# A change to a kernel

A Trainium2 kernel in raw Bass. Each change is traced through the code before it is run; then its result is given, and at the end why.

## The inputs

From the reference program:

~~~python
kernel_name = 'mk_conv_seq_d2_conv_nchw192_r2_618e9b'
~~~

The reference program's inputs, by name, type and shape:

~~~text
x: float32 [4, 96, 32, 32]
L0_conv_gamma: float32 [96]
L0_conv_beta: float32 [96]
L0_conv_W_in: float32 [96, 384]
L0_conv_conv_w: float32 [192, 4]
L0_conv_conv_b: float32 [192]
L0_conv_W_xproj: float32 [192, 38]
L0_conv_W_dt: float32 [6, 192]
L0_conv_b_dt: float32 [192]
L0_conv_A_log: float32 [192, 16]
L0_conv_D: float32 [192]
L0_conv_W_out: float32 [192, 96]
L1_conv_bn_gamma: float32 [96]
L1_conv_bn_beta: float32 [96]
L1_conv_qkv_w: float32 [288, 96]
L1_conv_qkv_b: float32 [288]
L1_conv_dm_w: float32 [49, 32, 7, 7]
L1_conv_dm_b: float32 [49]
L1_conv_rel_bias: float32 [49, 6]
L1_conv_proj_w: float32 [96, 96]
L1_conv_proj_b: float32 [96]
L1_conv_c1_w: float32 [384, 96]
L1_conv_c1_b: float32 [384]
L1_conv_c2_w: float32 [96, 384]
L1_conv_c2_b: float32 [96]
~~~

## The kernel

This version passes the check below. Parts that the changes do not touch are left out, as marked.

~~~python
from contextlib import ExitStack
import concourse.bass as bass
from concourse import mybir
import numpy as np
F32 = mybir.dt.float32
BF16 = mybir.dt.bfloat16
ALU = mybir.AluOpType
ACT = mybir.ActivationFunctionType
AX = mybir.AxisListType
B, C, H, W = 4, 96, 32, 32
L = H * W
HALF = L // 2
E_IN, N_ST, RANK, TAPS = 192, 16, 6, 4
# ... lines 14 to 18 left out
ROWS = 3 * 2 * N_ST + RANK
LOADS = [4, 7, 12, 8]
HEADS, HD, WIN = 6, 16, 7
# ... lines 22 to 28 stand in the diff
HH = HP // 2
# ... lines 30 to 41 stand in the diff
    return ap if direction == 0 else ap[:, ::-1]
def cols(th, n=HALF):
    return slice(th * n, (th + 1) * n)
TILE_ORDER = [("L", 0, 0), ("L", 1, 0), ("H", 0, 0), ("L", 0, 1), ("L", 1, 1), ("H", 0, 1),
              ("L", 2, 0), ("H", 1, 0), ("L", 3, 0), ("L", 2, 1), ("H", 1, 1), ("L", 3, 1)]
# ... lines 47 to 73 left out
DONE_AT = {p[1:]: p[0] + STEPS.get(p[1], 1) for p in PLAN}
# ... lines 75 to 79 left out
def tile_rows(t, b):
    return slice(0, E_LO) if TILE_ORDER[t][0] == "L" else slice(E_HI * (b % 2), E_HI * (b % 2) + E_HI)
def seq_slot(b, d):
    return 2 * (b % 2) + d
def tile_seqs(t):
    kind, i, d = TILE_ORDER[t]
# ... lines 86 to 92 stand in the diff
        def ps(name, shape):
            return ctx.enter_context(nc.psum_tensor(name, shape, F32))
        def sem(name):
            return ctx.enter_context(nc.semaphore(name))
# ... lines 97 to 99 left out
        w_dt = sb("w_dt", [ROWS, E_IN])
        w_out = sb("w_out", [128, 2, C])
# ... lines 102 to 107 stand in the diff
        xn = sb("xn", [C, B, PAD + L + PAD])
        var = sb("var", [C, L])
        t3, t4 = sb("t3", [128, L]), sb("t4", [128, L])
        conv_w_rows = t3[0:C, 0:TAPS * E_IN].rearrange("p (j e) -> p j e", j=TAPS)
        w_in = t3[0:C, TAPS * E_IN:(TAPS + 1) * E_IN]
# ... lines 113 to 128 left out
        loaded = [sem(f"loaded{i}") for i in range(4)]
# ... lines 130 to 144 left out
        soft_act = sem("soft_act")
        soft = sem("soft")
# ... lines 147 to 152 left out
        bu_done = sem("bu_done")
# ... lines 154 to 159 left out
        def J(*job):
            return JOBS.index(job) + 1
        def bank(*job):
            return f_ps[:, J(*job) % 2, :]
        def left(eng, n):
            same = [j for j in JOBS[:n] if (j[0] == "out") == (JOBS[n - 1][0] == "out")]
            eng.wait_ge(left_dve if JOBS[n - 1][0] == "out" else left_act, len(same))
# ... lines 167 to 171 left out
        def _(sp):
# ... lines 173 to 191 left out
            for group, done in zip(groups, loaded):
                for dst, src in group:
                    sp.dma_start(dst, src).then_inc(done, 16)
            for k in range(UNITS):
                tile, n = divmod(k, N_ST)
                if n == 0:
                    for b, d in tile_seqs(tile):
                        sp.wait_ge(c_stored[seq_slot(b, d)], 16 * (b // 2 + 1))
                if k >= C_RING:
                    sp.wait_ge(hc_done, k - C_RING + 1)
                kind, i, d = TILE_ORDER[tile]
# ... lines 203 to 213 left out
        def _(pe):
# ... lines 215 to 227 left out
            def conv_job(tile, th, j):
                kind, i, d = TILE_ORDER[tile]
                s = (2 * PAD - j if d else j) + th * HALF
                out = bank("conv", tile, th)
                if j == 0:
                    free(J("conv", tile, th))
                    pe.wait_ge(normalised, (i if kind == "L" else 2 * i + 1) + 1)
# ... lines 235 to 243 left out
            def xp_job(b, d, th, part):
                out = bank("xp", b, d, th)[0:ROWS, :]
                low, high = tile_of("L", b, d), tile_of("H", b // 2, d)
                if part == 0:
                    free(J("xp", b, d, th))
                    pe.wait_ge(xr_ready, CONVS.index(low) + 1)
                    pe.matmul(out, w_x[:, 0, :], xr_of(low)[:, cols(th)], start=True, stop=False)
                else:
                    pe.wait_ge(xr_ready, CONVS.index(high) + 1)
# ... lines 253 to 296 left out
            def spread_b(k):
# ... lines 298 to 300 left out
                if n == 0:
                    for s in tile_seqs(tile):
                        pe.wait_ge(st_done, SEQS.index(s) + 1)
# ... lines 304 to 330 left out
            pe.wait_ge(loaded[0], 16 * LOADS[0])
            for name, b in FIRST[0:4]:
                if name == "cen" and b == 1:
                    pe.wait_ge(loaded[1], 16 * LOADS[1])
# ... lines 335 to 341 left out
            pe.wait_ge(loaded[2], 16 * LOADS[2])
# ... lines 343 to 352 left out
            pe.wait_ge(loaded[3], 16 * LOADS[3])
# ... lines 354 to 363 left out
        def _(act):
            def leave(job, out, src, func=ACT.Identity, **kw):
                act.wait_ge(job_done, J(*job))
                nc.scalar.activation(out, src, func, **kw).then_inc(left_act, 1)
            def xi(b, s):
                return xn[:, b, PAD + s.start:PAD + s.stop]
            def center_left(b, th):
# ... lines 371 to 376 left out
                nc.scalar.activation(var[:, cols(th)], xi(b, cols(th)), ACT.Square).then_inc(squared, 1)
# ... lines 378 to 382 left out
            def affine(b):
                act.wait_ge(scaled, b + 1)
                nc.scalar.activation(xi(b, cols(0, L)), xi(b, cols(0, L)), ACT.Identity, scale=norm[:, 0:1],
                                     bias=norm[:, 1:2]).then_inc(normalised, 1)
            def conv_left(tile, th):
# ... lines 388 to 397 left out
                leave(("conv", tile, th), xr_of(tile)[:, cols(th)], bank("conv", tile, th),
                      bias=conv_b[:, kind_of(tile):kind_of(tile) + 1])
# ... lines 400 to 402 left out
            def xp_left(b, d, th):
                slot = seq_slot(b, d)
                if b >= 2 and th == 0:
                    act.wait_ge(c_stored[slot], 16)
                    act.wait_ge(st_done, SEQS.index((b - 2, d)) + 1)
                    act.wait_ge(job_done, J("dt", tile_of("H", 0, d), 1))
                leave(("xp", b, d, th), dbc[:, slot, cols(th)], bank("xp", b, d, th)[0:ROWS, :], ACT.Copy)
                if th == 1:
                    left(act, J("xp", b, d, 1))
                    act.dma_start(c_d[2 * b + d], dbc[N_ST:2 * N_ST, slot, :]).then_inc(c_stored[slot], 16)
                    if b >= 2:
                        act.wait_ge(spread, N_ST * (tile_of("H", 0, d) + 1))
# ... lines 415 to 421 left out
                nc.scalar.activation(mid[0:32, :], dbc[0:32, slot, :], ACT.Copy).then_inc(st_mid, 1)
            def dt_left(tile, th):
# ... lines 424 to 430 stand in the diff
                nc.scalar.activation(dt[:, tile % 2, cols(th)], bank("dt", tile, th), ACT.Relu,
                                     bias=b_dt[:, kind:kind + 1])
                nc.scalar.activation(t3[:, cols(th)], bank("dt", tile, th), ACT.Abs, bias=b_dt[:, kind:kind + 1])\
                    .then_inc(left_act, 1)
# ... lines 435 to 442 stand in the diff
                leave(("z", g, th), z[:, cols(th)], bank("z", g, th))
                if th == 1:
                    left(act, J("z", g, 1))
                    nc.scalar.activation(z[:, :], z[:, :], ACT.Silu).then_inc(z_ready, 1)
            def front(k):
                for at, name, *job in PLAN:
                    done = DONE_AT[(name, *job)]
# ... lines 450 to 467 left out
                    if done == k and name == "z":
                        z_left(*job)
            def decay(k):
                if k >= UNITS:
# ... lines 472 to 478 stand in the diff
                                     scale=a_neg[:, kind_of(tile), n:n + 1]).then_inc(exp_done, 1)
            def copy_y(k):
                tile, n = divmod(k - SUM_LAG, N_ST)
                if n == 0 and 0 < tile <= N_TILES and TILE_ORDER[tile - 1][2] == 0:
                    g = 3 * ((tile - 1) // 6) + (tile - 1) % 3
                    act.wait_ge(summed, N_ST * tile)
                    if g >= 3:
                        for b, _ in tile_seqs(group_tiles(g - 3)[0]):
                            act.wait_ge(job_done, J("out", g - 3, b, 1))
                    nc.scalar.activation(y[:, g % 3, :], y_ps[:, :], ACT.Copy).then_inc(y_copied, 1)
            act.wait_ge(loaded[0], 16 * LOADS[0])
# ... lines 490 to 501 left out
            act.wait_ge(loaded[2], 16 * LOADS[2])
# ... lines 503 to 527 left out
        def scale_norm(engine, eng, b):
            eng.wait_ge(inverse, b + 1)
            engine.tensor_tensor(xn[:, b, PAD:PAD + L], xn[:, b, PAD:PAD + L], var[:, :], ALU.mult)\
                .then_inc(scaled, 1)
        def rest(engine, eng, i):
            b, d = SEQS[i]
            slot = seq_slot(b, d)
            eng.wait_ge(st_high, i + 1)
            eng.wait_ge(c_stored[slot], 16 * (b // 2 + 1))
            engine.tensor_tensor(dbc[0:96, slot, :], dbc[0:96, slot, :], st[:, slot, :], ALU.subtract)\
                .then_inc(st_rest, 1)
        def lowest(engine, eng, i):
            slot = seq_slot(*SEQS[i])
# ... lines 541 to 569 stand in the diff
                    done = DONE_AT[(name, *job)]
                    if name == "xp" and job[2] == 1:
                        if done + 1 == k:
                            rest(nc.gpsimd, pool, SEQS.index(tuple(job[0:2])))
# ... lines 574 to 581 stand in the diff
                            soft_more(nc.gpsimd, pool, job[0])
                        if done + 4 == k:
                            soft_sum(nc.gpsimd, pool, job[0])
                        if done + 5 == k:
# ... lines 586 to 601 left out
        def _(dve):
            def add_out(g, b, th):
                dve.wait_ge(job_done, J("out", g, b, th))
# ... lines 605 to 607 left out
            def gate(g):
                f, r = group_tiles(g)
                kind = kind_of(f)
                dve.wait_ge(summed, N_ST * (r + 1))
                dve.wait_ge(skip_sum, g + 1)
                nc.vector.scalar_tensor_tensor(out=y_ps[:, :], in0=xr_of(f), scalar=d_skip[:, kind:kind + 1],
                                               in1=y_ps[:, :], op0=ALU.mult, op1=ALU.add).then_inc(y_skip, 1)
                dve.wait_ge(y_skip, g + 1)
                dve.wait_ge(z_ready, g + 1)
                nc.vector.tensor_tensor(y[:, g % 3, :], y_ps[:, :], z[:, :], ALU.mult).then_inc(gated, 1)
# ... lines 618 to 624 stand in the diff
            def scan(k):
                d = TILE_ORDER[k // N_ST][2]
                dve.wait_ge(exp_done, k + 1)
                dve.wait_ge(bu_done, k + 1)
                if k >= H_RING:
                    dve.wait_ge(hc_done, k - H_RING + 1)
                nc.vector.tensor_tensor_scan(
                    scan_order(h[:, k % H_RING, :], d), scan_order(a[:, k % A_RING, :], d),
                    scan_order(bu[:, k % 2, :], d), 0.0, ALU.mult, ALU.add).then_inc(scanned, 1)
            def front(k):
                for at, name, *job in PLAN:
                    if name == "out" and at == k:
                        add_out(*job)
                tile, n = divmod(k - SUM_LAG + 1, N_ST)
                if n == 0 and 0 < tile <= N_TILES and TILE_ORDER[tile - 1][2] == 1:
                    gate(3 * ((tile - 1) // 6) + (tile - 1) % 3)
# ... lines 641 to 646 stand in the diff
                j = slice(2 * part, 2 * part + 2)
                nc.vector.tensor_tensor(w_taps[:, j, :], conv_w_rows[:, j, :],
# ... lines 649 to 652 left out
            dve.wait_ge(loaded[2], 16 * LOADS[2])
            nc.vector.tensor_copy(pick[:, :, :], pick_f.unsqueeze(2).broadcast_to([ROWS - RANK, N_ST, 128]))\
                .then_inc(set_up, 1)
# ... lines 656 to 662 stand in the diff
            dt_times_x(nc.vector, dve, 0)
            lowest(nc.vector, dve, 0)
            dve.wait_ge(loaded[3], 16 * LOADS[3])
            for k in range(UNITS):
# ... lines 667 to 677 stand in the diff
            return ctx.enter_context(nc.sbuf_tensor(name, shape, dt))
        def ps(name, shape):
            return ctx.enter_context(nc.psum_tensor(name, shape, F32))
        def sem(name):
            return ctx.enter_context(nc.semaphore(name))
        qkv_w = sb("qkv_w", [C, 3 * C])
        qkv_s = sb("qkv_s", [C, 3 * C])
        qkv_b = sb("qkv_b", [128, 3])
# ... lines 686 to 692 stand in the diff
        w_odd = sb("w_odd", [128, WIN, 64])
        w_both = sb("w_both", [128, WIN, 64])
        eye = sb("eye", [128, 128])
        rel = sb("rel", [128, HEADS // 2])
        dm_b = sb("dm_b", [128, 1])
        proj_w, proj_b = sb("proj_w", [C, C]), sb("proj_b", [C, 1])
# ... lines 699 to 713 stand in the diff
        up = sb("up", [128, 3, L])
        sc_ps = ps("sc_ps", [128, 2, HALF])
        e_ps = ps("e_ps", [128, 2 * HALF])
        acc_ps = ps("acc_ps", [128, 2 * HALF])
        g_ps = ps("g_ps", [128, G_BANKS, HALF])
        mx = e_ps[:, 2 * HALF - W:]
        acc_v = acc_ps.rearrange("p (k c x) -> p k c x", k=2, x=W)
        loaded = [sem(f"l1_loaded{i}") for i in range(3)]
        padded = sem("padded")
        zeroed = sem("zeroed")
        bn_step = sem("bn_step")
# ... lines 725 to 733 left out
        dif_in = [sem(f"dif_in{i}") for i in range(2)]
# ... lines 735 to 741 stand in the diff
        soft = sem("soft")
# ... lines 743 to 748 left out
        o_stored = sem("o_stored")
        o_in = sem("o_in")
        out_s = sem("out_stored")
# ... lines 752 to 760 left out
        def job_list():
            seq = [("bias", 0), ("qkv", 0, 0), ("qkv", 0, 1), ("bias", 1), ("qkv", 0, 2), ("qkv", 0, 3), ("bias", 2),
                   ("qkv", 0, 4), ("qkv", 0, 5)]
            seq += [("qkv", b, i) for b in range(1, B) for i in range(6)]
            seq += [("mlp", b, i) for b in range(B) for i in range(10)]
            return {name: n + 1 for n, name in enumerate(seq)}
# ... lines 767 to 772 stand in the diff
        def load_odd(eng, image):
            b, hd = divmod(image, HEADS)
            p, slot = image // 2, image % X4_RING
            eng.wait_ge(odd_stored[hd // 4], 16 * (b + 1))
            src = qk_d[image, 0, 0]
            eng.dma_start(x4[:, slot, 0, :, :].rearrange("p y x -> p (y x)"),
                          bass.AP(src.tensor, src.offset, [[HP, 4], [3 * HH * HP, 2 * HD], [1, H // 2 * HP]]))\
                .then_inc(odd_in[p % 2], 16)
        def load_dif(eng, image):
            b, hd = divmod(image, HEADS)
            p, slot = image // 2, image % X4_RING
            eng.wait_ge(dif_stored[hd // 4], 16 * (b + 1))
            for plane, taps in ((1, 4), (2, 3)):
                src = qk_d[image, 0, plane]
                eng.dma_start(x4[0:32 * taps, slot, plane, :, :].rearrange("p y x -> p (y x)"),
                              bass.AP(src.tensor, src.offset, [[HP, taps], [3 * HH * HP, 2 * HD], [1, H // 2 * HP]]))\
                    .then_inc(dif_in[p % 2], 16)
        @block.sync
        def _(sp):
# ... lines 792 to 802 left out
            def store_odd(b, m):
                heads = (4, 2)[m]
                left(sp, ("qkv", b, 2 * m + 1))
                sp.dma_start(qk_d[HEADS * b + 4 * m:HEADS * b + 4 * m + heads, :, 0].rearrange("i c n -> (i c) n"),
                             qk[0:32 * heads, m, 0, :, :].rearrange("p y x -> p (y x)"))\
                    .then_inc(odd_stored[m], 16)
            def store_dif(b, m):
                heads = (4, 2)[m]
                sp.wait_ge(differed, 2 * (2 * b + m) + 2)
                sp.dma_start(qk_d[HEADS * b + 4 * m:HEADS * b + 4 * m + heads, :, 1:].rearrange("i c s n -> (i c) s n"),
                             qk[0:32 * heads, m, 2:4, :, :].rearrange("p s y x -> p s (y x)"))\
# ... lines 814 to 822 stand in the diff
                    sp.wait_ge(pp, pp_before(j - 1))
# ... lines 824 to 849 stand in the diff
            with nc.allow_non_contiguous_dma(reason="small weights"):
                for dst, src in first:
                    sp.dma_start(dst, src).then_inc(loaded[0], 16)
                sp.wait_ge(padded, 1)
                for dst, src in second:
                    sp.dma_start(dst, src).then_inc(loaded[1], 16)
# ... lines 856 to 874 stand in the diff
                    store_dif(b, m)
                store_v(b)
                if b < 3:
                    load_tile(b - 1)
            for j in range(TILES):
                store_o(j)
                if j + 2 < TILES:
                    load_tile(j + 2)
# ... lines 883 to 893 stand in the diff
                if job > G_BANKS:
                    left(pe, list(JOB)[job - G_BANKS - 1])
            def bank(job):
                return g_ps[:, job % G_BANKS, :]
            def bias(m):
# ... lines 899 to 928 left out
            def mlp(b, i):
                n = JOB["mlp", b, i]
                free(n)
                if i < 2:
                    if i == 0:
                        pe.wait_ge(o_in, 16 * (b + 1))
                    pe.matmul(bank(n)[0:C, :], proj_w[:, :], o[:, cols(i)], start=True, stop=True)\
                        .then_inc(job_done, 1)
# ... lines 937 to 943 stand in the diff
                    left(pe, ("mlp", b, 4 + 3 * th))
                    for m in range(3):
                        mm = pe.matmul(bank(n)[0:C, :], c2_w[:, m, :], up[:, m, cols(th)], start=(m == 0),
                                       stop=(m == 2))
                    mm.then_inc(job_done, 1)
            pe.wait_ge(loaded[0], 16 * L1_LOADS[0])
            pe.wait_ge(bn_step, BN_DONE)
# ... lines 951 to 954 left out
            pe.wait_ge(loaded[1], 16 * L1_LOADS[1])
            pe.wait_ge(w_ready, 1)
            for p in range(PAIRS):
                score(p)
# ... lines 959 to 966 stand in the diff
        def _(act):
            def qkv(b, i):
# ... lines 969 to 972 left out
                src = g_ps[0:rows, n % G_BANKS, :]
                if m < 2:
# ... lines 975 to 977 left out
                    at0 = qk[0:rows, m, 0, 8 * th + 1, R:R + W]
                    dst = bass.AP(at0.tensor, at0.offset, [list(at0.ap[0]), [HH * HP + HP, 2], [HP, 8], [1, W]])
# ... lines 980 to 987 stand in the diff
            def store_scores(p):
                if p == 0:
                    act.wait_ge(rel_ready, 1)
                for q, plane in enumerate((2, 0, 1)):
                    act.wait_ge(scored, 3 * p + q + 1)
                    if p >= 2 and q == 0:
                        act.wait_ge(sc_stored[p % 2], 32 * (p // 2))
                    if q == 0:
                        nc.scalar.activation(sc[:, p % 2, plane, :], sc_ps[:, (3 * p + q) % 2, :], ACT.Identity,
                                             bias=rel[:, p % 3:p % 3 + 1]).then_inc(sc_out, 1)
# ... lines 998 to 1007 stand in the diff
                for i in range(2):
                    load_dif(act, 2 * p + i)
            def exps(j):
                act.wait_ge(less, j + 1)
                nc.scalar.activation(at[:, j % 2], at[:, j % 2], ACT.Exp).then_inc(exped, 1)
                act.wait_ge(exped, j + 1)
                if j:
                    act.wait_ge(pv, row_start(j - 1, DVE_ROWS[j - 1] - 1) + 1)
                nc.scalar.activation(e_rows(0, DVE_ROWS[j]), at[:, j % 2, 0:WIN * DVE_ROWS[j], :], ACT.Copy)\
                    .then_inc(e_copied, 1)
            def mlp(b):
                for i in range(2, 8):
                    n = JOB["mlp", b, i]
                    m, th = (i - 2) % 3, (i - 2) // 3
                    act.wait_ge(job_done, n)
                    nc.scalar.activation(up[:, m, cols(th)], g_ps[:, n % G_BANKS, :], ACT.Gelu,
                                         bias=c1_b[:, m:m + 1]).then_inc(left_act, 1)
            act.wait_ge(bn_step, BN_VAR)
            nc.scalar.activation(bn_scale[:, :], bn_mv[:, 1:2], ACT.Sqrt, bias=bn[:, 2:3]).then_inc(bn_step, 1)
            act.wait_ge(zeroed, 1)
            for m in range(3):
                act.wait_ge(left_dve, m + 1)
                if m == 2:
# ... lines 1031 to 1041 stand in the diff
                    load_x4(p + 2)
# ... lines 1043 to 1057 stand in the diff
        def _(pool):
            def fold(base, first):
                for n, (lo, hi) in enumerate((((0, 3), (4, 7)), ((0, 2), (2, 4)))):
                    pool.wait_ge(pp, base + n)
                    nc.gpsimd.tensor_tensor(prod_p[:, lo[0]:lo[1]], prod_p[:, lo[0]:lo[1]], prod_p[:, hi[0]:hi[1]],
                                            ALU.add).then_inc(pp, 1)
                pool.wait_ge(pp, base + 2)
                if first:
                    nc.gpsimd.tensor_tensor(acc_p[:, :, :], prod_p[:, 0], prod_p[:, 1], ALU.add).then_inc(pp, 1)
                    return
                nc.gpsimd.tensor_tensor(prod_p[:, 0], prod_p[:, 0], prod_p[:, 1], ALU.add).then_inc(pp, 1)
                pool.wait_ge(pp, base + 3)
# ... lines 1070 to 1080 stand in the diff
                        pool.wait_ge(normed, j)
                    if base:
                        pool.wait_ge(pp, base)
                    product(nc.gpsimd, j, dy, 0, WIN, at[:, j % 2, WIN * dy:WIN * dy + WIN, :],
                            prod_p[:, :, :, :]).then_inc(pp, 1)
                    fold(base + 1, n == 0)
        @block.vector
        def _(dve):
            nc.vector.memset(w_even[:, :, :], 0.0)
            nc.vector.memset(w_odd[:, :, :], 0.0)
# ... lines 1091 to 1099 stand in the diff
            dve.wait_ge(loaded[0], 16 * L1_LOADS[0])
            dve.wait_ge(bn_step, BN_VAR + 2)
            nc.vector.tensor_tensor(bn_scale[:, :], bn_scale[:, :], bn[:, 0:1], ALU.mult).then_inc(bn_step, 1)
            dve.wait_ge(bn_step, BN_VAR + 3)
            nc.vector.tensor_tensor(bn_shift[:, :], bn_mv[:, 0:1], bn_scale[:, :], ALU.mult).then_inc(bn_step, 1)
            dve.wait_ge(bn_step, BN_VAR + 4)
            nc.vector.tensor_tensor(bn_shift[:, :], bn[:, 1:2], bn_shift[:, :], ALU.subtract).then_inc(bn_step, 1)
            nc.vector.tensor_scalar(qkv_s[:, :], qkv_w[:, :], bn_scale[:, 0:1], None, ALU.mult).then_inc(bn_step, 1)
            def bias(m):
                rows, n = (128, 64, C)[m], JOB["bias", m]
                dve.wait_ge(job_done, n)
                nc.vector.scalar_tensor_tensor(out=qkv_bias[0:rows, m:m + 1], in0=g_ps[0:rows, n % G_BANKS, 0:1],
                                               scalar=qkv_b[0:rows, m:m + 1], in1=qkv_scale[0:rows, m:m + 1],
                                               op0=ALU.add, op1=ALU.mult).then_inc(left_dve, 1)
            def differences(b, m):
                rows = (128, 64)[m]
                odd, even = qk[0:rows, m, 0], qk[0:rows, m, 1]
                left(dve, ("qkv", b, 2 * m + 1))
                if b:
                    dve.wait_ge(dif_stored[m], 16 * b)
                nc.vector.tensor_tensor(qk[0:rows, m, 2], even, odd, ALU.subtract).then_inc(differed, 1)
                nc.vector.tensor_tensor(qk[0:rows, m, 3, 0:HH - 1], even[:, 1:], odd[:, 0:HH - 1], ALU.subtract)\
                    .then_inc(differed, 1)
            def mlp_out(b, i):
                n = JOB["mlp", b, i]
                bias = proj_b if i < 2 else c2_b
# ... lines 1126 to 1136 stand in the diff
                    .then_inc(soft, 1)
                dve.wait_ge(soft, 3 * j + 1)
                nc.vector.tensor_tensor(at[:, j % 2], at[:, j % 2], mx.unsqueeze(1).broadcast_to([128, K2, W]),
                                        ALU.subtract).then_inc(less, 1)
            def row(j, dy):
# ... lines 1142 to 1145 left out
                if dy == 0:
                    product(nc.vector, j, dy, 0, 2, e, acc_v).then_inc(pv, 1)
                    product(nc.vector, j, dy, 2, WIN, e, prod_v[:, 2:]).then_inc(pv, 1)
                    n = 2
                else:
                    product(nc.vector, j, dy, 0, WIN, e, prod_v[:, :, :, :]).then_inc(pv, 1)
                    n = 1
                for k in range(2 * n - 2, WIN - 1, 2):
                    dve.wait_ge(pv, base + n)
                    nc.vector.tensor_tensor(acc_v, acc_v, prod_v[:, k:k + 2], ALU.add).then_inc(pv, 1)
                    n += 1
                dve.wait_ge(pv, base + n)
                nc.vector.tensor_tensor(acc_v[:, 0], acc_v[:, 0], prod_v[:, WIN - 1], ALU.add).then_inc(pv, 1)
            def tile(j):
                dve.wait_ge(exped, j + 1)
                nc.vector.tensor_reduce(den[:, 0, :], at[:, j % 2].rearrange("p k x -> p x k"), AX.X, ALU.add)\
# ... lines 1162 to 1168 stand in the diff
                        maximum(j + 1)
                    for m, i in DVE_MLP.get((j, dy), ()):
# ... lines 1171 to 1176 stand in the diff
                nc.vector.tensor_tensor(acc_p[:, :, :], acc_p[:, :, :], acc_v[:, 1], ALU.add).then_inc(pv, 1)
                dve.wait_ge(pv, base + 1)
                nc.vector.tensor_tensor(acc_v[:, 0], acc_v[:, 0], acc_p[:, :, :], ALU.add).then_inc(pv, 1)
# ... lines 1180 to 1186 stand in the diff
            bias(0)
            dve.wait_ge(zeroed, 1)
            differences(0, 0)
            bias(1)
            bias(2)
            dve.wait_ge(loaded[1], 16 * L1_LOADS[1])
            nc.vector.tensor_tensor(w_both[:, :, :], w_even[:, :, :], w_odd[:, :, :], ALU.add).then_inc(w_ready, 1)
            nc.vector.tensor_scalar(rel[:, :], rel[:, :], dm_b[:, 0:1], None, ALU.add).then_inc(rel_ready, 1)
            differences(0, 1)
            for b in range(1, B - 1):
                for m in range(2):
                    differences(b, m)
            maximum(0)
            for m in range(2):
                differences(B - 1, m)
            for j in range(TILES):
                tile(j)
# ... lines 1204 to 1216 stand in the diff
    q_scale[:, 0:2] = np.tile(np.repeat([HD ** -0.5, 1.0], HD), 4)[:, None]
    return {"center": center, "ident": np.eye(128), "pick": np.tile(np.eye(2 * N_ST, N_ST), (3, 1)),
# ... lines 1219 to 1251 left out
~~~

## The check

Each version is built for the chip and then run in the instruction-level simulator with its race detector on. The run must end, and the outputs must be finite and agree with the reference within bounds. A version can fail by a data race, a semaphore race, a deadlock, NaN or inf, wrong values, a read of memory that it has not written, or a refusal by the build. The simulator fills memory that was never written with NaN and refuses most reads of bytes that still belong to an earlier tile. The race detector takes semaphore waits and drains, with what follows from them, as order. Queue order serves between TensorE's matmuls and transposes, except in the row-tile case below; on another engine it does not order a compute instruction's write after an earlier compute instruction's read, whatever the distance. It also counts as data races, when nothing orders them, two engines on one PSUM bank and 32-partition quadrant, reads included; two matmuls from different row tiles of one tiling mode into one bank and quadrant; and two Pool instructions in which different Q7 cores both read or both write the same 16 partitions, the cores being counted from each operand's start partition. A wait on an engine's compute instruction covers its earlier compute instructions. Most reads of SBUF or PSUM bytes last written under another tensor's name are refused, padding included.

## Change 1, to the kernel above

~~~diff
--- before.py
+++ after.py
@@ -22,7 +22,6 @@
 K2 = WIN * WIN
 R = WIN // 2
 HP = H + 2 * R
-V_ROW = HD * HP
 IMAGES = B * HEADS
 PAIRS = IMAGES // 2
 TILES = IMAGES // 4
@@ -30,12 +29,14 @@
 X4_RING = 4
 G_BANKS = 2
 BN_EPS = 1e-5
-BN_VAR, BN_DONE = 2 * B + 1, 2 * B + 7
+BN_VAR, BN_DONE = 3, 9
 L1_LOADS = [7, 7, 6]
 DVE_ROWS = (4, 4, 4, 4, 4, 4)
-DVE_MLP = {(4, 0): ((0, 0),), (4, 1): ((0, 8),), (4, 2): ((1, 0),), (4, 3): ((1, 8),), (5, 2): ((2, 0),),
-           (5, 3): ((2, 8),)}
-EXP_AFTER = (1, 3, 6, 8, 10)
+DVE_MLP = {(3, 0): ((0, 0),), (4, 0): ((0, 8),), (4, 1): ((1, 0),), (4, 3): ((1, 8),), (5, 2): ((2, 0),),
+           (5, WIN): ((2, 8),)}
+MLP0_AFTER = {8: (0, 1), 9: range(2, 8), 10: (8, 9)}
+GELU0_AFTER = 9
+EXP_AFTER = ((1, 2), (3, 2), (6, 0), (8, 1), (10, 2))
 LOAD_O = (1, 3, 4, 5)
 LAST_TILE = [(HEADS * b + HEADS - 1) // 4 for b in range(B)]
 def scan_order(ap, direction):
@@ -86,7 +87,7 @@
     return [(i, d)] if kind == "L" else [(2 * i, d), (2 * i + 1, d)]
 def tile_of(kind, i, d):
     return TILE_ORDER.index((kind, i, d))
-def mamba(nc, t, x1, c_d):
+def mamba(nc, t, x1, bn_stats, c_d):
     with ExitStack() as ctx:
         def sb(name, shape, dt=F32):
             return ctx.enter_context(nc.sbuf_tensor(name, shape, dt))
@@ -102,6 +103,7 @@
         a_neg = sb("a_neg", [128, 2, N_ST])
         conv_b, b_dt, d_skip = (sb(n, [128, 2]) for n in ("conv_b", "b_dt", "d_skip"))
         norm = sb("norm", [C, 3])
+        minus_one = sb("minus_one", [128, 1])
         center = sb("center", [C, 2, C])
         ident = sb("ident", [128, 128])
         pick = sb("pick", [ROWS - RANK, N_ST, 128], BF16)
@@ -424,7 +426,7 @@
                 kind = kind_of(tile)
                 if th == 0:
                     if tile:
-                        act.wait_ge(soft, 5 * tile)
+                        act.wait_ge(soft, 4 * tile)
                     if tile >= 2:
                         act.wait_ge(exp_done, N_ST * (tile - 1))
                 act.wait_ge(job_done, J("dt", tile, th))
@@ -435,8 +437,14 @@
             def softplus(tile):
                 left(act, J("dt", tile, 1))
                 nc.scalar.activation(t3[:, :], t3[:, :], ACT.Exp, scale=-1.0).then_inc(soft_act, 1)
-                act.wait_ge(soft_act, 2 * tile + 1)
+                act.wait_ge(soft_act, 4 * tile + 1)
                 nc.scalar.activation(t4[:, :], t3[:, :], ACT.Ln, bias=1.0).then_inc(soft_act, 1)
+                if tile >= 2:
+                    act.wait_ge(bu_done, N_ST * (tile - 1))
+                nc.scalar.activation(u[:, tile % 2, :], t3[:, :], ACT.Identity, bias=1.0).then_inc(soft_act, 1)
+                act.wait_ge(soft_act, 4 * tile + 3)
+                nc.scalar.activation(u[:, tile % 2, :], u[:, tile % 2, :], ACT.Identity, bias=minus_one[:, 0:1])\
+                    .then_inc(soft_act, 1)
             def z_left(g, th):
                 if g and th == 0:
                     act.wait_ge(gated, g)
@@ -472,7 +480,7 @@
                     return
                 tile, n = divmod(k, N_ST)
                 if n == 0:
-                    act.wait_ge(soft, 5 * tile + 4)
+                    act.wait_ge(soft, 4 * tile + 3)
                 if k >= A_RING:
                     act.wait_ge(scanned, k - A_RING + 1)
                 nc.scalar.activation(a[:, k % A_RING, :], dt[:, tile % 2, :], ACT.Exp,
@@ -541,29 +549,24 @@
             eng.wait_ge(st_mid, 2 * i + 2)
             engine.tensor_tensor(st[0:32, slot, :], dbc[0:32, slot, :], mid[0:32, :], ALU.subtract)\
                 .then_inc(st_done, 1)
-        def soft_one(engine, eng, tile):
-            eng.wait_ge(soft_act, 2 * tile + 2)
-            if tile >= 2:
-                eng.wait_ge(bu_done, N_ST * (tile - 1))
-            engine.tensor_scalar(u[:, tile % 2, :], t3[:, :], 1.0, 1.0, ALU.add, ALU.subtract).then_inc(soft, 1)
         def soft_lost(engine, eng, tile):
-            eng.wait_ge(soft, 5 * tile + 1)
+            eng.wait_ge(soft_act, 4 * tile + 4)
             engine.tensor_tensor(t4[:, :], t4[:, :], u[:, tile % 2, :], ALU.subtract).then_inc(soft, 1)
         def soft_more(engine, eng, tile):
-            eng.wait_ge(soft, 5 * tile + 2)
+            eng.wait_ge(soft, 4 * tile + 1)
             engine.tensor_tensor(t4[:, :], t4[:, :], t3[:, :], ALU.add).then_inc(soft, 1)
         def soft_sum(engine, eng, tile):
-            eng.wait_ge(soft, 5 * tile + 3)
+            eng.wait_ge(soft, 4 * tile + 2)
             engine.tensor_tensor(dt[:, tile % 2, :], dt[:, tile % 2, :], t4[:, :], ALU.add).then_inc(soft, 1)
         def dt_times_x(engine, eng, tile):
-            eng.wait_ge(soft, 5 * tile + 4)
+            eng.wait_ge(soft, 4 * tile + 3)
             eng.wait_ge(xr_ready, CONVS.index(tile) + 1)
             engine.tensor_tensor(u[:, tile % 2, :], dt[:, tile % 2, :], xr_of(tile), ALU.mult).then_inc(soft, 1)
         @block.gpsimd
         def _(pool):
             def skip(g):
                 f, r = group_tiles(g)
-                pool.wait_ge(soft, 5 * (r + 1))
+                pool.wait_ge(soft, 4 * (r + 1))
                 nc.gpsimd.tensor_tensor(xr_of(f), xr_of(f), xr_of(r), ALU.add).then_inc(skip_sum, 1)
             def front(k):
                 for at, name, *job in PLAN:
@@ -574,8 +577,6 @@
                         if done + 2 == k:
                             lowest(nc.gpsimd, pool, SEQS.index(tuple(job[0:2])))
                     if name == "dt" and job[1] == 1:
-                        if done + 1 == k:
-                            soft_one(nc.gpsimd, pool, job[0])
                         if done + 2 == k:
                             soft_lost(nc.gpsimd, pool, job[0])
                         if done + 3 == k:
@@ -618,7 +619,7 @@
             def times_b(k):
                 tile, n = divmod(k, N_ST)
                 if n == 0:
-                    dve.wait_ge(soft, 5 * (tile + 1))
+                    dve.wait_ge(soft, 4 * (tile + 1))
                 dve.wait_ge(spread, k + 1)
                 nc.vector.tensor_tensor(bu[:, k % 2, :], bu[:, k % 2, :], u[:, tile % 2, :], ALU.mult)\
                     .then_inc(bu_done, 1)
@@ -641,6 +642,7 @@
             for b in range(B):
                 nc.vector.memset(xn[:, b, 0:PAD], 0.0)
                 nc.vector.memset(xn[:, b, PAD + L:], 0.0)
+            nc.vector.memset(minus_one[:, :], -1.0)
             nc.vector.memset(norm[:, 2:3], LN_EPS).then_inc(set_up, 1)
             dve.wait_ge(loaded[1], 16 * LOADS[1])
             for part in range(2):
@@ -656,7 +658,6 @@
             dve.wait_ge(a_exp, 1)
             nc.vector.tensor_scalar(a_neg[:, :, :], a_neg[:, :, :], -1.0, None, ALU.mult).then_inc(set_up, 1)
             rest(nc.vector, dve, 0)
-            soft_one(nc.vector, dve, 0)
             soft_lost(nc.vector, dve, 0)
             soft_more(nc.vector, dve, 0)
             soft_sum(nc.vector, dve, 0)
@@ -667,11 +668,14 @@
                 times_b(k)
                 scan(k)
                 front(k)
+            for n in range(2 * B - 2):
+                left(dve, J("out", 4, n // 2, 1) if n // 2 == 2 else J("out", 4, 3, 1))
+                nc.vector.bn_stats(bn_stats[:, n, :], x1[:, n // 2, cols(n % 2)])
             gate(5)
             for _, *job in LAST:
                 add_out(*job)
             left(dve, len(JOBS))
-def attention(nc, t, x1, scratch):
+def attention(nc, t, x1, bn_stats, scratch):
     scores_d, v_d, o_d, qk_d = scratch
     with ExitStack() as ctx:
         def sb(name, shape, dt=F32):
@@ -686,7 +690,6 @@
         qkv_bias = sb("qkv_bias", [128, 3])
         qkv_scale = sb("qkv_scale", [128, 3])
         bn = sb("bn", [C, 3])
-        bn_stats = sb("bn_stats", [C, 2 * B, nc.vector.BN_STATS_DIM])
         bn_mv = sb("bn_mv", [C, nc.vector.BN_AGGR_DIM])
         bn_scale, bn_shift = sb("bn_scale", [C, 1]), sb("bn_shift", [C, 1])
         w_even = sb("w_even", [128, WIN, 64])
@@ -699,15 +702,14 @@
         c1_w, c1_b = sb("c1_w", [C, 4 * C]), sb("c1_b", [128, 3])
         c2_w, c2_b = sb("c2_w", [128, 3, C]), sb("c2_b", [C, 1])
         qk = sb("qk", [128, 2, 4, HH, HP])
-        v = sb("v", [C, 2, H, HP])
+        v = sb("v", [C, 2, HP, HP])
         x4 = sb("x4", [128, X4_RING, 3, H // 2, HP])
         sc = sb("sc", [128, 2, 3, HALF])
         at = sb("at", [128, 2, K2, W])
         den = sb("den", [128, 2, W])
-        vw = sb("vw", [128, 2, WIN, HD, HP])
+        vw = sb("vw", [128, 2, HD, WIN, HP])
         prod_v = sb("prod_v", [128, WIN, HD, W])
         prod_p = sb("prod_p", [128, WIN, HD, W])
-        zeros = prod_p[0:IMAGES].rearrange("p k c x -> p (k c x)")[:, 0:R * V_ROW]
         acc_p = sb("acc_p", [128, HD, W])
         o_t = sb("o_t", [128, HD, W])
         o = sb("o", [C, L])
@@ -735,7 +737,6 @@
         scored = sem("scored")
         sc_out = sem("sc_out")
         sc_stored = [sem(f"sc_stored{i}") for i in range(2)]
-        sides = sem("sides")
         v_stored = [sem(f"v_stored{b}") for b in range(B)]
         at_in = [sem(f"at_in{i}") for i in range(2)]
         vw_in = [sem(f"vw_in{i}") for i in range(2)]
@@ -767,6 +768,8 @@
         JOB = job_list()
         def by_dve(name):
             return name[0] == "bias" or name[0] == "mlp" and name[2] not in range(2, 8)
+        def parity(b, e):
+            return x1[:, b, :].rearrange("p (r e x) -> p r e x", e=2, x=W)[:, :, e, :]
         def left(eng, name):
             mine = [n for n in JOB if by_dve(n) == by_dve(name)]
             eng.wait_ge(left_dve if by_dve(name) else left_act, mine.index(name) + 1)
@@ -814,9 +817,8 @@
                     .then_inc(dif_stored[m], 16)
             def store_v(b):
                 left(sp, ("qkv", b, 5))
-                for hd in range(HEADS):
-                    sp.dma_start(v_d[HEADS * b + hd, R:R + H].rearrange("y c x -> c y x"),
-                                 v[HD * hd:HD * hd + HD, b % 2, :, :]).then_inc(v_stored[b], 16)
+                sp.dma_start(v_d[HEADS * b:HEADS * (b + 1)].rearrange("i c n -> (i c) n"),
+                             v[:, b % 2].rearrange("p y x -> p (y x)")).then_inc(v_stored[b], 16)
             def load_tile(j):
                 if j >= 2:
                     sp.wait_ge(pv, pv_before(j - 1))
@@ -824,26 +826,25 @@
                 for i in range(2):
                     sp.wait_ge(sc_stored[i], 32 * (j + 1))
                 for i in range(4):
-                    src = scores_d[4 * j + i]
+                    sp.dma_start(at[32 * i:32 * i + 32, j % 2, :, :],
+                                 scores_d[4 * j + i].rearrange("k (y x) -> y k x", x=W)).then_inc(at_in[j % 2], 16)
+                for b in range(4 * j // HEADS, (4 * j + 3) // HEADS + 1):
+                    sp.wait_ge(v_stored[b], 16)
+                for i in range(4):
                     for e in range(2):
-                        sp.dma_start(at[32 * i + 16 * e:32 * i + 16 * e + 16, j % 2, :, :],
-                                     src[:, e].rearrange("k (r x) -> r k x", x=W)).then_inc(at_in[j % 2], 16)
-                sp.wait_ge(sides, 32)
-                for b in range(4 * j // HEADS, (4 * j + 3) // HEADS + 1):
-                    sp.wait_ge(v_stored[b], 16 * HEADS)
-                for i in range(4):
-                    src = v_d[4 * j + i]
-                    win = bass.AP(src.tensor, src.offset, [[V_ROW, 2], [2 * V_ROW, H // 2], [1, WIN * V_ROW]])
-                    sp.dma_start(vw[32 * i:32 * i + 32, j % 2].rearrange("p r c x -> p (r c x)"), win)\
-                        .then_inc(vw_in[j % 2], 16)
+                        src = v_d[4 * j + i, 0]
+                        win = bass.AP(src.tensor, src.offset + e * HP,
+                                      [[2 * HP, H // 2], [HP * HP, HD], [1, WIN * HP]])
+                        at0 = 32 * i + 16 * e
+                        sp.dma_start(vw[at0:at0 + 16, j % 2].rearrange("p c r x -> p c (r x)"), win)\
+                            .then_inc(vw_in[j % 2], 16)
             def store_o(j):
                 sp.wait_ge(normed, j + 1)
                 for i in range(4):
-                    for e in range(2):
-                        sp.dma_start(o_d[4 * j + i].rearrange("c (r e x) -> e r c x", e=2, x=W)[e],
-                                     o_t[32 * i + 16 * e:32 * i + 16 * e + 16, :, :]).then_inc(o_stored, 16)
+                    sp.dma_start(o_d[4 * j + i].rearrange("c (y x) -> y c x", x=W), o_t[32 * i:32 * i + 32, :, :])\
+                        .then_inc(o_stored, 16)
             def load_o(b):
-                sp.wait_ge(o_stored, 128 * (LAST_TILE[b] + 1))
+                sp.wait_ge(o_stored, 64 * (LAST_TILE[b] + 1))
                 if b:
                     sp.wait_ge(job_done, JOB["mlp", b - 1, 1])
                 sp.dma_start(o[:, :], o_d[HEADS * b:HEADS * (b + 1)].rearrange("i c n -> (i c) n")).then_inc(o_in, 16)
@@ -856,19 +857,20 @@
             sp.wait_ge(zeroed, 1)
             store_odd(0, 0)
             load_odd(sp, 0)
+            load_odd(sp, 1)
             store_dif(0, 0)
-            load_odd(sp, 2)
             load_dif(sp, 0)
-            load_dif(sp, 2)
+            load_dif(sp, 1)
+            for image in (2, 3):
+                load_odd(sp, image)
+            for image in (2, 3):
+                load_dif(sp, image)
+            store_odd(0, 1)
+            store_dif(0, 1)
+            store_v(0)
             with nc.allow_non_contiguous_dma(reason="small weights"):
                 for dst, src in third:
                     sp.dma_start(dst, src).then_inc(loaded[2], 16)
-            store_odd(0, 1)
-            store_dif(0, 1)
-            sp.wait_ge(zeroed, 3)
-            for side in (0, R + H):
-                sp.dma_start(v_d[:, side:side + R].rearrange("i r c x -> i (r c x)"), zeros).then_inc(sides, 16)
-            store_v(0)
             for b in range(1, B):
                 for m in range(2):
                     store_odd(b, m)
@@ -883,11 +885,10 @@
                 if j in LOAD_O:
                     load_o(LOAD_O.index(j))
             for b in range(B):
-                for th in range(2):
-                    left(sp, ("mlp", b, 8 + th))
-                    sp.dma_start(t["out"][b][:, cols(th)], x1[:, b, cols(th)]).then_inc(out_s, 16)
-            sp.wait_ge(out_s, 32 * B)
-            sp.wait_ge(o_stored, 32 * IMAGES)
+                left(sp, ("mlp", b, 9))
+                sp.dma_start(t["out"][b], x1[:, b, :]).then_inc(out_s, 16)
+            sp.wait_ge(out_s, 16 * B)
+            sp.wait_ge(o_stored, 16 * IMAGES)
         @block.tensor
         def _(pe):
             def free(job):
@@ -937,7 +938,7 @@
                 elif i < 8:
                     m, th = (i - 2) % 3, (i - 2) // 3
                     left(pe, ("mlp", b, th))
-                    pe.matmul(bank(n)[:, :], c1_w[:, 128 * m:128 * m + 128], x1[:, b, cols(th)], start=True,
+                    pe.matmul(bank(n)[:, :], c1_w[:, 128 * m:128 * m + 128], parity(b, th), start=True,
                               stop=True).then_inc(job_done, 1)
                 else:
                     th = i - 8
@@ -959,8 +960,11 @@
                 if p + 1 < B:
                     for i in range(6):
                         qkv(p + 1, i)
-            pe.wait_ge(loaded[2], 16 * L1_LOADS[2])
-            for b in range(B):
+                if p == 7:
+                    pe.wait_ge(loaded[2], 16 * L1_LOADS[2])
+                for i in MLP0_AFTER.get(p, ()):
+                    mlp(0, i)
+            for b in range(1, B):
                 for i in range(10):
                     mlp(b, i)
         @block.scalar
@@ -980,8 +984,8 @@
                     src = src.rearrange("p (t u x) -> p u t x", u=2, x=W)
                 else:
                     if b >= 2 and th == 0:
-                        act.wait_ge(v_stored[b - 2], 16 * HEADS)
-                    dst = v[:, b % 2, 16 * th:16 * th + 16, R:R + W]
+                        act.wait_ge(v_stored[b - 2], 16)
+                    dst = v[:, b % 2, R + 16 * th:R + 16 * th + 16, R:R + W]
                     src = src.rearrange("p (y x) -> p y x", x=W)
                 nc.scalar.activation(dst, src, ACT.Identity, bias=qkv_bias[0:rows, m:m + 1],
                                      scale=qkv_scale[0:rows, m:m + 1]).then_inc(left_act, 1)
@@ -998,10 +1002,12 @@
                     else:
                         nc.scalar.activation(sc[:, p % 2, plane, :], sc_ps[:, (3 * p + q) % 2, :], ACT.Copy)\
                             .then_inc(sc_out, 1)
+                    if (p, q) in EXP_AFTER:
+                        exps(EXP_AFTER.index((p, q)))
                 act.wait_ge(sc_out, 3 * p + 3)
                 for i in range(2):
-                    act.dma_start(scores_d[2 * p + i], sc[64 * i:64 * i + K2, p % 2, 0:2, :])\
-                        .then_inc(sc_stored[p % 2], 16)
+                    act.dma_start(scores_d[2 * p + i].rearrange("k (e n) -> k e n", e=2),
+                                  sc[64 * i:64 * i + K2, p % 2, 0:2, :]).then_inc(sc_stored[p % 2], 16)
             def load_x4(p):
                 for i in range(2):
                     load_odd(act, 2 * p + i)
@@ -1031,11 +1037,6 @@
                     act.wait_ge(zeroed, 2)
                 for i in range(2):
                     qkv(0, 2 * m + i)
-                if m == 0:
-                    load_odd(act, 1)
-                    load_odd(act, 3)
-                    load_dif(act, 1)
-                    load_dif(act, 3)
             for p in range(PAIRS):
                 store_scores(p)
                 if p + 2 < PAIRS:
@@ -1043,15 +1044,15 @@
                 if p + 1 < B:
                     for i in range(6):
                         qkv(p + 1, i)
-                if p in EXP_AFTER:
-                    exps(EXP_AFTER.index(p))
-            for b in range(B):
+                if p == GELU0_AFTER:
+                    mlp(0)
+            for b in range(1, B):
                 if b == 2:
                     exps(TILES - 1)
                 mlp(b)
         def product(engine, j, dy, lo, hi, e, prod):
-            win = vw[:, j % 2, dy]
-            shifted = bass.AP(win.tensor, win.offset + lo, [list(win.ap[0]), [1, hi - lo], [HP, HD], [1, W]])
+            win = vw[:, j % 2, :, dy, :]
+            shifted = bass.AP(win.tensor, win.offset + lo, [list(win.ap[0]), [1, hi - lo], [WIN * HP, HD], [1, W]])
             return engine.tensor_tensor(prod, shifted, e[:, lo:hi].unsqueeze(2).broadcast_to([128, hi - lo, HD, W]),
                                         ALU.mult)
         @block.gpsimd
@@ -1070,11 +1071,9 @@
                 nc.gpsimd.tensor_tensor(acc_p[:, :, :], acc_p[:, :, :], prod_p[:, 0], ALU.add).then_inc(pp, 1)
             nc.gpsimd.memset(qk[:, :, :, :, :], 0.0).then_inc(zeroed, 1)
             nc.gpsimd.memset(v[:, :, :, :], 0.0).then_inc(zeroed, 1)
-            nc.gpsimd.memset(zeros, 0.0).then_inc(zeroed, 1)
-            pool.wait_ge(sides, 32)
             for j in range(TILES):
                 pool.wait_ge(exped, j + 1)
-                pool.wait_ge(vw_in[j % 2], 64 * (j // 2 + 1))
+                pool.wait_ge(vw_in[j % 2], 128 * (j // 2 + 1))
                 for n, dy in enumerate(range(DVE_ROWS[j], WIN)):
                     base = pp_before(j) + max(5 * n - 1, 0)
                     if n == 0 and j:
@@ -1091,9 +1090,9 @@
             nc.vector.memset(rel[:, :], 0.0)
             nc.vector.memset(dm_b[:, :], 0.0)
             nc.vector.memset(bn[:, 2:3], BN_EPS).then_inc(padded, 1)
-            for n in range(2 * B):
+            for n in range(2 * B - 2, 2 * B):
                 nc.vector.bn_stats(bn_stats[:, n, :], x1[:, n // 2, cols(n % 2)]).then_inc(bn_step, 1)
-            dve.wait_ge(bn_step, 2 * B)
+            dve.wait_ge(bn_step, 2)
             nc.vector.bn_aggr(bn_mv[:, :], bn_stats[:, :, :]).then_inc(bn_step, 1)
             dve.wait_ge(bn_step, BN_VAR + 1)
             nc.vector.reciprocal(bn_scale[:, :], bn_scale[:, :]).then_inc(bn_step, 1)
@@ -1126,11 +1125,12 @@
                 dve.wait_ge(job_done, n)
                 if i >= 8:
                     left(dve, ("mlp", b, i - 8))
-                nc.vector.scalar_tensor_tensor(out=x1[:, b, cols(i % 2)], in0=g_ps[0:C, n % G_BANKS, :],
-                                               scalar=bias[:, 0:1], in1=x1[:, b, cols(i % 2)],
+                nc.vector.scalar_tensor_tensor(out=parity(b, i % 2),
+                                               in0=g_ps[0:C, n % G_BANKS, :].rearrange("p (r x) -> p r x", x=W),
+                                               scalar=bias[:, 0:1], in1=parity(b, i % 2),
                                                op0=ALU.add, op1=ALU.add).then_inc(left_dve, 1)
             def maximum(j):
-                dve.wait_ge(at_in[j % 2], 128 * (j // 2 + 1))
+                dve.wait_ge(at_in[j % 2], 64 * (j // 2 + 1))
                 if j:
                     dve.wait_ge(less, j)
                 nc.vector.tensor_reduce(mx, at[:, j % 2].rearrange("p k x -> p x k"), AX.X, ALU.max)\
@@ -1162,7 +1162,7 @@
                     .then_inc(soft, 1)
                 dve.wait_ge(soft, 3 * j + 2)
                 nc.vector.reciprocal(den[:, 1, :], den[:, 0, :]).then_inc(soft, 1)
-                dve.wait_ge(vw_in[j % 2], 64 * (j // 2 + 1))
+                dve.wait_ge(vw_in[j % 2], 128 * (j // 2 + 1))
                 dve.wait_ge(e_copied, j + 1)
                 for dy in range(DVE_ROWS[j]):
                     if dy == DVE_ROWS[j] - 1 and j + 1 < TILES:
@@ -1171,6 +1171,9 @@
                         mlp_out(m, i)
                         mlp_out(m, i + 1)
                     row(j, dy)
+                for m, i in DVE_MLP.get((j, WIN), ()):
+                    mlp_out(m, i)
+                    mlp_out(m, i + 1)
                 base = row_start(j, DVE_ROWS[j])
                 dve.wait_ge(pv, base)
                 dve.wait_ge(pp, pp_before(j + 1))
@@ -1180,7 +1183,7 @@
                 dve.wait_ge(pv, base + 2)
                 dve.wait_ge(soft, 3 * j + 3)
                 if j:
-                    dve.wait_ge(o_stored, 128 * j)
+                    dve.wait_ge(o_stored, 64 * j)
                 nc.vector.tensor_tensor(o_t[:, :, :], acc_v[:, 0],
                                         den[:, 1, :].unsqueeze(1).broadcast_to([128, HD, W]),
                                         ALU.mult).then_inc(normed, 1)
@@ -1204,13 +1207,14 @@
             for i in (0, 1, 8, 9):
                 mlp_out(B - 1, i)
 def program(nc, t):
-    scratch = (nc.dram_tensor("scores_d", (IMAGES, K2, 2, HALF), F32, kind="Internal").ap(),
-               nc.dram_tensor("v_d", (IMAGES, HP, HD, HP), F32, kind="Internal").ap(),
+    scratch = (nc.dram_tensor("scores_d", (IMAGES, K2, L), F32, kind="Internal").ap(),
+               nc.dram_tensor("v_d", (IMAGES, HD, HP * HP), F32, kind="Internal").ap(),
                nc.dram_tensor("o_d", (IMAGES, HD, L), F32, kind="Internal").ap(),
                nc.dram_tensor("qk_d", (IMAGES, 2 * HD, 3, HH * HP), F32, kind="Internal").ap())
-    with nc.sbuf_tensor("x1", [C, B, L], F32) as x1:
-        mamba(nc, t, x1, nc.dram_tensor("c_d", (2 * B, N_ST, L), F32, kind="Internal").ap())
-        attention(nc, t, x1, scratch)
+    with nc.sbuf_tensor("x1", [C, B, L], F32) as x1, \
+            nc.sbuf_tensor("bn_stats", [C, 2 * B, nc.vector.BN_STATS_DIM], F32) as bn_stats:
+        mamba(nc, t, x1, bn_stats, nc.dram_tensor("c_d", (2 * B, N_ST, L), F32, kind="Internal").ap())
+        attention(nc, t, x1, bn_stats, scratch)
 def constants():
     center = np.stack([np.eye(C) - 1.0 / C, np.full((C, C), 1.0 / C)], 1)
     q_scale = np.ones((128, 3))
~~~

### Trace

1. Hunks in order.
- Constants: `BN_VAR, BN_DONE = 3, 9`; `DVE_MLP` moved; `MLP0_AFTER`, `GELU0_AFTER` new; `EXP_AFTER` becomes (pair, q) tuples.
- mamba: takes `bn_stats`; new `minus_one`; `u` is written by two ScalarE Identity activations in place of `soft_one`; `soft` counts 4 per tile, `soft_act` 4 per tile; six `bn_stats` run before `gate(5)`.
- attention: `v` gains padded rows, `vw` becomes [128, 2, HD, WIN, HP], `zeros` and `sides` go.
- SP: one v store per batch, 4 `at` loads and 8 `vw` loads per tile, 4 `o` stores; early x4 loads move from ScalarE to SP.
- MLP: x1 is addressed by `parity`; mlp(0) is interleaved in the PE and ScalarE pair loops; `exps` moves inside `store_scores`.
- DRAM scratch shapes change; `bn_stats` is allocated beside `x1`.

2. Softplus counts. Per tile, `soft_act` gets Exp 4t+1, Ln 4t+2, Identity 4t+3, Identity 4t+4. The second Identity waits for 4t+3 and `soft_lost` for 4t+4. `soft` gets lost 4t+1, more 4t+2, sum 4t+3, product 4t+4. The readers wait `4 * tile + 3` (decay), `4 * (tile + 1)` (times_b) and `4 * (r + 1)` (skip). All agree.

3. The new write of `u`. For tile 2, slot 0 was read by times_b of tile 0; `act.wait_ge(bu_done, N_ST * (tile - 1))` is 16, all of tile 0. For tiles 0 and 1 nothing earlier used the slot. `minus_one` is set by VectorE before the `set_up` increment. ScalarE first reads it after the dt job of tile 0, which comes after the conv matmuls, whose weights `w_taps` VectorE makes later in its queue; the exact PE wait is in left-out lines. Arithmetic: 1+t3 is rounded once, then 1 is taken off, the same value as `soft_one`.

4. BatchNorm statistics. The six early calls read batches 0 to 2 after `left(dve, J("out", 4, ...))`. That wait is on VectorE's own `left_dve`, so the group 4 jobs must already have been issued by `front`; the contents of `PLAN` and `LAST` are left out. The remaining two calls bring `bn_step` to 2, `bn_aggr` makes it 3 = `BN_VAR`, Sqrt 4, and so on to 9 = `BN_DONE`. Consistent.

5. Value layout. `v` rows go to `R + 16 * th`, and the pad is zeroed by `memset(v)` before `zeroed` 2, which ScalarE waits for at m == 2. The window for parity e starts at `e * HP` with step 2·HP; the last row is 31, so rows 31 to 37 of 38 are read, in bounds. Partition 32i+16e+r holds row 2r+e. Scores are stored as (e, r, x), and `k (y x) -> y k x` puts 16e+r on the same partition. `o` keeps this order, and `parity(b, e)` puts it back into x1. `vw_in` is 8 × 16 = 128 per tile, `at_in` 4 × 16 = 64, `o_stored` 64. All match their waits.

6. Space in attention. qk 23104, x4 29184, vw 34048, two products 28672, v 11552, at 12544, sc 12288, up 12288, x1 16384 and the smaller tensors come to about 200000 bytes, against roughly 208 KiB usable per partition by the Trainium skill's SBUF page. There is room.

7. The moved `exps`: can ScalarE reach it with its inputs on the way? `store_scores(p)` runs q = 0, 1, 2, and after each activation `if (p, q) in EXP_AFTER: exps(...)`. Only after the q loop does it `act.dma_start(scores_d[2 * p + i]...)` and increment `sc_stored[p % 2]`. `EXP_AFTER[0]` is (1, 2), so `exps(0)` is issued inside `store_scores(1)`, before the two stores of pair 1.

8. `exps(0)` starts with `act.wait_ge(less, 1)`. The first `less` increment belongs to `maximum(0)` on VectorE, which starts with `dve.wait_ge(at_in[0], 64)`. `at_in[0]` is incremented by `load_tile(0)`, which first runs `sp.wait_ge(sc_stored[i], 32 * (j + 1))` for i = 0 and 1, that is 32 on both. `sc_stored[0]` gets its 32 from pair 0. `sc_stored[1]` gets its first 32 only from pair 1, whose stores come after `exps(0)` in ScalarE's own queue. Tile 0 is images 0 to 3, pairs 0 and 1, so the data really is needed. ScalarE waits for itself through VectorE and SP.

9. A second cycle at the same place: before `maximum(0)` VectorE runs `differences(b, m)` for b = 1 and 2. `differences(2, 0)` waits for `left(dve, ("qkv", 2, 1))`, a ScalarE increment. ScalarE issues qkv(2) in iteration p = 1 after `store_scores(1)` returns, so it too stands behind `exps(0)`. The earlier form called `exps` at the end of iteration p = 1, after both the stores and qkv(2).

10. The other entries. (3, 2) for tile 1 has the same fault: pair 3 is stored after it. (6, 0) for tile 2 follows the store of pair 5, (8, 1) that of pair 7, (10, 2) that of pair 9. These three close.

11. Interleaved mlp(0). PE runs mlp(0, 0..1) after pair 8, needing `o_in` from tiles 0 and 1; mlp(0, 2) frees a bank left by VectorE at (3, 0), whose `exps(3)` is at (8, 1), ahead of ScalarE's `mlp(0)` at p = 9. JOB order is kept. No cycle is found there.

12. Weighing: layout, counts and space hold. The wait in step 8 cannot be met on any schedule, since queue order on ScalarE puts the pair 1 stores behind it. The run is forecast to stop with ScalarE at `less`, VectorE at its left_act wait, and SP at or before `sc_stored[1]`, before any value can be compared.

Verdict before the run: it deadlocks (chance of passing: 3 in 100).

### Result

The version deadlocked.

~~~text
DeadlockException: Deadlock detected!
simulate(): machine quiescent with 23 timeline(s) still parked — deadlock:
  Core 0: DVE waits for ACT, ACT waits for DVE.
  Core 0: DVE is stuck at I-7087 (EventSemaphore, just before kernel.py:1119): left_act (Sem148) is 12 and must be >= 14. ACT I-6569 (Activation, kernel.py:990) would add 1, but comes 11 instructions after I-6550, where ACT is stuck; 35 more instructions would add to it.
  Core 0: ACT is stuck at I-6550 (Activation, kernel.py:1018): less (Sem172) is 0 and must be >= 1. DVE I-7097 (TensorTensor, kernel.py:1139) would add 1, but comes 7 instructions after I-7087, where DVE is stuck; 5 more instructions would add to it.
  Core 0: PL is stuck at I-6858 (EventSemaphore, just before kernel.py:1056): exped (Sem173) is 0 and must be >= 1. ACT I-6550 (Activation, kernel.py:1018) would add 1, but ACT is stuck at it; 5 more instruct
~~~

## Trying a fix

Steps 8 and 9 name it: ACT at `less` 1 is `exps(0)`, placed by (1, 2) before pair 1's stores and qkv(2). DVE's `left_act` 14, at 12, is step 9's `differences(2, 0)`. Step 10's (3, 2) moves too; (2, 0) and (4, 0) follow every input.

~~~diff
--- before.py
+++ after.py
@@ -37,5 +37,5 @@
 MLP0_AFTER = {8: (0, 1), 9: range(2, 8), 10: (8, 9)}
 GELU0_AFTER = 9
-EXP_AFTER = ((1, 2), (3, 2), (6, 0), (8, 1), (10, 2))
+EXP_AFTER = ((2, 0), (4, 0), (6, 0), (8, 1), (10, 2))
 LOAD_O = (1, 3, 4, 5)
 LAST_TILE = [(HEADS * b + HEADS - 1) // 4 for b in range(B)]
~~~

At (2, 0), pairs 0 and 1 are stored and qkv(2) is issued; at (4, 0), pairs 2 and 3 are stored and qkv(3) is issued. `maximum(0)` and `maximum(1)` can then run, and the later entries already close. No count or tensor changes. The remaining risk is a race or wrong value that the deadlock hid, in the new layouts, the early x4 loads or the interleaved mlp(0); none was found. Chance of passing: 85 in 100.

The patched version passed the check.

The run confirms that moving `exps(0)` and `exps(1)` lets the program end with right values in the simulator; the patched version was not run on a chip. The patch cures the fault and adds no wait. It gives up the earlier places in pairs 1 and 3: `exps(0)` and `exps(1)` now follow the first activation of pairs 2 and 4, slightly later in queue order than in the original kernel. The (3, 2) half was not tested alone, and the code shows no further entry to mend.

## Why change 1 failed

The rule is in the code and the message: a wait whose increment depends, directly or through another engine, on an instruction later on the waiting engine's own queue is never met. In the original kernel `exps(0)` and `exps(1)` came at the end of iterations p = 1 and p = 3, behind those pairs' stores. The strict FIFO for ScalarE on the Trainium skill's PSUM page, and the unsatisfiable waits on its page on hangs, say that a chip would hang as well; not run.

The trace in hindsight. The verdict was right, and step 12's parking places for ScalarE and VectorE match the message. Step 9 names the reported cycle. Step 8's cycle through `sc_stored[1]` follows from the code, though the message, as far as printed, does not show it; the patched version has neither. The counts of steps 2, 4 and 5 hold when recounted, `bn_step` ending at 9 and `vw_in` at 128 among them. Steps 3 and 4 rested partly on left-out lines (the PE wait on `w_taps`, and `PLAN` and `LAST`). The patched version keeps those lines, and its pass settles these doubts and the interleaving of step 11 in the simulator only.

To carry over. When a call holding a semaphore wait is moved earlier on an in-order engine, list what that engine used to issue before it, and check through every other engine that no increment the wait depends on now comes later on the same queue.
